# A change to a kernel

A Trainium2 kernel in Tile. Each change is traced through the code before it is run; then its result is given, and at the end why.

## The inputs

The reference program's inputs, by name, type and shape:

~~~text
x: float32 [2, 2048, 512]
ctx_768: float32 [2, 128, 384]
g_xattn: float32 [2]
g_ffn: float32 [2]
L0_xattn_Wq: float32 [512, 512]
L0_xattn_bq: float32 [512]
L0_xattn_Wkv: float32 [1024, 384]
L0_xattn_bkv: float32 [1024]
L0_xattn_Wo: float32 [512, 512]
L0_xattn_bo: float32 [512]
L0_ffn_w_router: float32 [512]
L0_ffn_W_qkv: float32 [1536, 512]
L0_ffn_W_out: float32 [512, 512]
L0_ffn_g1: float32 [512]
L0_ffn_g2: float32 [512]
L0_ffn_W1: float32 [1365, 512]
L0_ffn_W2: float32 [1365, 512]
L0_ffn_W3: float32 [512, 1365]
L1_xattn_Wq: float32 [512, 1024]
L1_xattn_Wk: float32 [384, 1024]
L1_xattn_Wv: float32 [384, 1024]
L1_xattn_Wo: float32 [1024, 512]
L1_xattn_bo: float32 [512]
L1_ffn_w1: float32 [2048, 512]
L1_ffn_conv_w: float32 [2048, 1, 3]
L1_ffn_conv_b: float32 [2048]
L1_ffn_w2: float32 [512, 2048]
~~~

## The kernel

This version passes the check below. Parts that the changes do not touch are left out, as marked.

~~~python
# ... lines 1 to 5 stand in the diff
from concourse.bass import ds, ts
from concourse.masks import make_causal_mask, make_identity
from concourse._compat import with_exitstack
F32 = mybir.dt.float32
BF16 = mybir.dt.bfloat16
AF = mybir.ActivationFunctionType
ALU = mybir.AluOpType
AX = mybir.AxisListType
PSUM = bass.MemoryType.PSUM
P = 128
B, S, D = 2, 2048, 512
NT = B * S // P
TPB = S // P
BLK = 512
TB = BLK // P
NBLK = S // BLK
DC = D // P
M = 128
CC = 384 // P
H = 16
CAP = 256
# ... lines 27 to 29 left out
HC = HID // P
# ... lines 31 to 35 left out
def flamingo_kernel(ctx: ExitStack, tc: tile.TileContext, a: dict, out: bass.AP):
    nc = tc.nc
    const = ctx.enter_context(tc.tile_pool(name="const", bufs=1))
    small = ctx.enter_context(tc.tile_pool(name="small", bufs=4))
    def psum_pool(stack, name, bufs):
        return stack.enter_context(tc.tile_pool(name=name, bufs=bufs, space=PSUM))
    ident = const.tile([P, P], F32, name="ident")
    make_identity(nc, ident)
    identb = const.tile([P, P], BF16, name="identb")
    nc.vector.tensor_copy(identb, ident)
# ... lines 46 to 71 left out
    def ln_stats(tiles, name):
        n = len(tiles)
        st = small.tile([P, n, 6], F32, name=name + "_st", tag="ln_st")
        mv = small.tile([P, n, 2], F32, name=name + "_mv", tag="ln_mv")
        for i, t in enumerate(tiles):
# ... lines 77 to 83 left out
    def transpose_block(pool_ps, tag, tiles, evac):
        for d in range(DC):
            pt = pool_ps.tile([P, BLK], F32, name="ptr", tag=tag)
            for i, t in enumerate(tiles):
                nc.tensor.transpose(pt[:, ts(i, P)], t[:, ts(d, P)], ident)
            evac(d, pt)
    def softmax_rows(sc, n, width, pool, rowpool, out_tile):
        nmx = rowpool.tile([P, n], F32, name="nmx", tag=f"nmx{n}")
        nc.vector.tensor_reduce(nmx, sc, AX.X, ALU.max, negate=True)
        den = rowpool.tile([P, n], F32, name="den", tag=f"den{n}")
        for h in range(n):
            nc.scalar.activation(
                out_tile[:, h, :],
                sc[:, h, :],
                AF.Exp,
                bias=nmx[:, h : h + 1],
# ... lines 100 to 109 left out
    class CrossWeights:
        def __init__(self, L, nE, bias, g, st, side):
            self.L, self.nE, self.bias, self.g = L, nE, bias, g
            E = nE * P
            w = st.enter_context(tc.tile_pool(name=L + "w", bufs=1, side=side))
            self.wq = w.tile([P, DC, E], F32, name=L + "wq")
            self.wo = w.tile([P, nE, D], F32, name=L + "wo")
            self.bo = w.tile([P, D], F32, name=L + "bo")
            self.kT = w.tile([P, B, nE, M], F32, name=L + "kT")
            self.v = w.tile([P, B, E], F32, name=L + "v")
            if bias:
                self.bq = w.tile([P, nE], F32, name=L + "bq")
                self.bk = w.tile([P, nE], F32, name=L + "bk")
        def load_context(self, st, side):
            L, E = self.L, self.nE * P
            wkv = st.enter_context(tc.tile_pool(name=L + "wkv", bufs=1, side=side))
            self.ctxT = wkv.tile([P, CC, B * M], F32, name=L + "ctxT")
# ... lines 127 to 132 left out
            if self.bias:
                self.bv = wkv.tile([P, E], F32, name=L + "bv")
                nc.sync.dma_start(out=self.bv, in_=a[L + "bv"].partition_broadcast(P))
        def load_rest(self):
            L = self.L
# ... lines 138 to 140 left out
        def keys_values(self, mm):
            nE, bias = self.nE, self.bias
            for e in range(nE):
                pk = mm([P, B * M], "pk")
# ... lines 145 to 153 left out
                if bias:
# ... lines 155 to 160 left out
            for b in range(B):
                for n in range(nE * P // 512):
                    pv = mm([P, 512], "pv")
                    for c in range(CC):
                        nc.tensor.matmul(
                            pv,
                            self.ctxT[:, c, ts(b, M)],
# ... lines 168 to 172 left out
                    if bias:
                        nc.vector.tensor_tensor(to, pv, self.bv[:, ts(n, 512)], ALU.add)
                    else:
                        nc.scalar.copy(to, pv)
                    yield
    def cross_attention(
        W, act, hold, ps_mm, ps_sc, ps_o, row, xnT_bufs, ahead, rows_of, after_block, beside,
        after_units=lambda: None,
    ):
        L, nE, bias = W.L, W.nE, W.bias
        E = nE * P
        dh = E // H
        hpc = P // dh
        cpg = 4 // hpc
        scale = 1.0 / math.sqrt(dh)
# ... lines 188 to 202 stand in the diff
                e = grp * cpg + c
                pq = ps_mm.tile([P, BLK], F32, name="pq", tag="mm")
                for d in range(DC):
                    nc.tensor.matmul(
                        pq,
                        W.wq[:, d, ts(e, P)],
                        xnT[:, d, :],
                        start=(d == 0),
                        stop=(d == DC - 1),
                    )
                if bias:
                    nc.scalar.activation(
                        qT[c], pq, AF.Identity, scale=scale, bias=W.bq[:, e : e + 1]
                    )
                else:
                    nc.scalar.activation(qT[c], pq, AF.Copy, scale=scale)
            return qT
        def scores(b, qT, e):
            sc = [ps_sc.tile([P, TB, M], F32, name="sc", tag="sc") for _ in range(hpc)]
            for t in range(TB):
                for h in range(hpc):
                    r = slice(h * dh, (h + 1) * dh)
                    nc.tensor.matmul(
                        sc[h][:, t, :],
                        qT[e % cpg][r, ts(t, P)],
                        W.kT[r, b, e, :],
                        start=True,
                        stop=True,
# ... lines 231 to 237 stand in the diff
            tp = ps_o.tile([P, TB, P], F32, name="tp", tag="o")
            for t in range(TB):
                nc.tensor.transpose(tp[:, t, :], A[:, t, :], ident)
            nc.vector.tensor_copy(AT, tp.rearrange("p t n -> p (t n)"))
        def values(b, AT, OT, grp):
            for c in range(cpg):
                po = ps_o.tile([P, BLK], F32, name="po", tag="o")
                for h in range(hpc):
                    hd = grp * 4 + c * hpc + h
                    nc.tensor.matmul(
                        po[h * dh : (h + 1) * dh, :],
                        W.v[:, b, ts(hd, dh)],
                        AT[c * hpc + h],
                        start=True,
                        stop=True,
                    )
                OT.append(hold.tile([P, BLK], F32, name="OT", tag="OT", bufs=nE + cpg))
                nc.scalar.copy(OT[-1], po)
        def back(n, residual, OT):
# ... lines 257 to 262 stand in the diff
                    nc.tensor.matmul(
                        pp,
                        OT[e][:, ts(i, P)],
                        W.wo[:, e, :],
                        start=(e == 0),
                        stop=(e == nE - 1),
                    )
                    if e == nE // 2 - 1:
                        yield
                nc.vector.scalar_tensor_tensor(t, pp, W.g, t, ALU.mult, ALU.add)
                if i == TB - 1:
                    after_block(n, tiles)
# ... lines 275 to 314 stand in the diff
    score = selp.tile([P, NT], F32, name="score")
    xs = [selp.tile([P, D], F32, name=f"xs{i}") for i in range(4)]
    x1_d = [dramp.tile([S, D], F32, name=f"x1_d{b}") for b in range(B)]
    x_d = [dramp.tile([S, D], F32, name=f"x_d{b}") for b in range(B)]
    idx = selp.tile([P, 4], mybir.dt.uint32, name="idx")
    place = selp.tile([P, TPB, 2], BF16, name="place")
    for k, pat in ((0, [[1, TPB]]), (1, [[0, TPB]])):
# ... lines 322 to 331 left out
    s2 = ExitStack()
    keepp = s2.enter_context(tc.tile_pool(name="keepp", bufs=1))
    g1 = keepp.tile([P, DC], F32, name="g1")
    g2 = keepp.tile([P, DC], F32, name="g2")
# ... lines 336 to 343 left out
    def selected_pools(st):
        return (
            st.enter_context(tc.tile_pool(name="sel_act", bufs=1)),
            st.enter_context(tc.tile_pool(name="sel_row", bufs=4)),
        )
    def rms_rows(tiles, gcol, dst, mm, pool, r=None):
        hn = [pool.tile([P, D], F32, name="hn", tag="hn", bufs=2) for _ in tiles]
        if r is None:
            ss = keepp.tile([P, 2], F32, name="rms_ss", tag="rms_ss", bufs=2)
            for i, t in enumerate(tiles):
# ... lines 354 to 356 left out
        for i, t in enumerate(tiles):
            nc.vector.tensor_scalar(hn[i], t, r[:, i : i + 1], None, ALU.mult)
        yield
        for d in range(0, DC, 2):
            pt = mm([P, 2, CAP], "ptr")
            for k in range(2):
                for i, t in enumerate(hn):
                    nc.tensor.transpose(pt[:, k, ts(i, P)], t[:, ts(d + k, P)], ident)
            for k in range(2):
                nc.vector.tensor_scalar(
                    dst[:, d + k, :], pt[:, k, :], gcol[:, d + k : d + k + 1], None, ALU.mult
                )
            yield
    def selected_attention(b, mm, sc_tile, o_tile, together, pools, bufs):
        pool, row = pools
        rows = xs[2 * b : 2 * b + 2]
        wv = pool.tile([P, DC, D], F32, name="wv2", tag="wvo", bufs=1)
        nc.sync.dma_start(out=wv, in_=row_tiles(a["WqkvT"])[:, :, ds(2 * D, D)])
        def load_qk(c):
            w = pool.tile([P, DC, 2, P], F32, name="wqk", tag="wqk", bufs=bufs)
# ... lines 377 to 381 left out
        wqk = load_qk(0)
        mv, rstd = ln_stats(rows, f"lns{b}")
        yield
        for i, t in enumerate(rows):
# ... lines 386 to 391 left out
        def wide(name):
            return keepp.tile([P, DC, CAP], F32, name=name, tag="wide", bufs=2)
        hT = wide("hT")
        yield from rms_rows(rows, g1, hT, mm, pool, r)
        v2 = pool.tile([P, 2, D], F32, name="v2", tag="v2", bufs=1)
        for i in range(2):
            pv = mm([P, D], "pv2")
            for d in range(DC):
                nc.tensor.matmul(
                    pv, hT[:, d, ts(i, P)], wv[:, d, :], start=(d == 0), stop=(d == DC - 1)
                )
            nc.scalar.copy(v2[:, i, :], pv)
            yield
        wout = pool.tile([P, DC, D], F32, name="wout", tag="wvo", bufs=1)
        nc.sync.dma_start(out=wout, in_=row_tiles(a["WoutT"]))
        OT = wide("OT2")
        def queries_keys(c):
            nonlocal wqk
            qk = []
            for k, name in enumerate(("qc", "kc")):
                pt = mm([P, CAP], name)
                for d in range(DC):
                    nc.tensor.matmul(
                        pt, wqk[:, d, k, :], hT[:, d, :], start=(d == 0), stop=(d == DC - 1)
                    )
                qk.append(pool.tile([P, CAP], F32, name=name, tag=name, bufs=bufs))
                if name == "qc":
# ... lines 419 to 425 stand in the diff
        def probabilities(qc, kc):
            A = pool.tile([P, 4, 3, P], F32, name="A2", tag="A2", bufs=bufs)
            m3 = row.tile([P, 4, 3], F32, name="m3", tag="m3")
            den = row.tile([P, 4, 2], F32, name="den2", tag="den2")
            rden = row.tile([P, 4, 2], F32, name="rden2", tag="rden2")
            for h0 in range(0, 4, together):
                heads = range(h0, h0 + together)
                sc = {h: sc_tile([P, 3, P], "sc2") for h in heads}
                for k, nk in ((0, 1), (1, 2)):
                    for h in heads:
                        r = slice(32 * h, 32 * h + 32)
                        nc.tensor.matmul(
                            sc[h][:, k : k + nk, :],
                            qc[r, ts(k, P)],
                            kc[r, 0 : nk * P],
                            start=True,
                            stop=True,
                        )
                for h in heads:
                    nc.vector.tensor_tensor(A[:, h], sc[h], mask, ALU.add)
                    nc.vector.tensor_reduce(m3[:, h, :], A[:, h], AX.X, ALU.max, negate=True)
                    nc.vector.tensor_tensor(
                        m3[:, h, 1:2], m3[:, h, 1:2], m3[:, h, 2:3], ALU.min
                    )
                    for k, nk in ((0, 1), (1, 2)):
                        nc.scalar.activation(
                            A[:, h, k : k + nk, :],
                            A[:, h, k : k + nk, :],
                            AF.Exp,
                            bias=m3[:, h, k : k + 1],
                            accum_out=den[:, h, k : k + 1],
                        )
                yield
            nc.vector.reciprocal(rden, den)
            for k, to in ((0, A[:, :, 0, :]), (1, A[:, :, 1, :]), (1, A[:, :, 2, :])):
                nc.gpsimd.tensor_tensor(
                    to, to, rden[:, :, k : k + 1].to_broadcast([P, 4, P]), ALU.mult
                )
            return A
        def values(A, c):
            AT = pool.tile([P, 3, 4, P], F32, name="AT2", tag="AT2", bufs=bufs)
            for k in range(3):
                tp = o_tile([P, 4, P], "tp2")
# ... lines 469 to 475 stand in the diff
                    nc.tensor.matmul(
                        po[32 * h : 32 * h + 32, cols],
                        v2[:, kt, ts(c * 4 + h, 32)],
                        AT[:, k, h, :],
                        start=(k < 2),
                        stop=(k != 1),
                    )
            nc.scalar.copy(OT[:, c, :], po)
            yield
# ... lines 485 to 495 stand in the diff
        if behind:
            yield from values(*behind)
        for i in range(2):
            xa[2 * b + i] = keepp.tile([P, D], F32, name="xa", tag="xa", bufs=2)
        for i, t in enumerate(rows):
            pp = mm([P, D], "pp2")
            for c in range(DC):
                nc.tensor.matmul(
                    pp,
                    OT[:, c, ts(i, P)],
                    wout[:, c, :],
                    start=(c == 0),
                    stop=(c == DC - 1),
                )
            nc.scalar.copy(xa[2 * b + i], pp)
# ... lines 511 to 513 left out
        yield from rms_rows(rows, g2, h2T[b], mm, pool)
    AHEAD = 3
    def feed_forward(b, ps_acc, mm, work):
        w13, gT = {}, {}
        acc = [ps_acc.tile([P, D], F32, name=f"acc{i}", tag=f"acc{i}") for i in range(2)]
        def load(f):
            n = min(P, DFF - f * P)
            w1c = wst.tile([P, DC, P], F32, name="w1c", tag="w1c")
# ... lines 522 to 524 left out
            w2c = wst.tile([P, DC, P], F32, name="w2c", tag="w2c")
# ... lines 526 to 543 left out
        for f in range(NF):
            n = min(P, DFF - f * P)
            pu, pw = mm([P, CAP], "pu"), mm([P, CAP], "pw")
            for pt, wt in ((pu, w13[f][0]), (pw, w13[f][1])):
                for d in range(DC):
                    nc.tensor.matmul(
                        pt[:n, :],
# ... lines 551 to 553 left out
                        stop=(d == DC - 1),
                    )
            su = fact.tile([P, CAP], F32, name="su", tag="su")
            nc.scalar.activation(su[:n, :], pu[:n, :], AF.Silu)
            gT[f] = fact.tile([P, CAP], F32, name="gT", tag="gT")
# ... lines 559 to 563 left out
            for w, n in work:
                for _ in range(n):
                    next(w, None)
        down(NF - 1)
        for w, _ in work:
            for _ in w:
                pass
# ... lines 571 to 583 left out
    def raw_pools(st):
        return (
            st.enter_context(tc.tile_pool(name="raw4", bufs=8)),
            st.enter_context(tc.tile_pool(name="tmp4", bufs=2)),
        )
    def ternary(k, mm, raw, tmp):
# ... lines 590 to 592 left out
        for n in range(8):
# ... lines 594 to 603 left out
            wr.append(t)
# ... lines 605 to 608 left out
        tot = mm([P, 8], "wtot")
# ... lines 610 to 616 left out
        for n in range(8):
            q = tmp.tile([P, half], F32, name="wq", tag="wq")
            nc.scalar.activation(q, wr[n], AF.Copy, scale=sw, bias=RND)
# ... lines 620 to 628 left out
                    in_=to.rearrange("p (i m) -> p i m", i=2),
                )
            if n % 2 == 1:
                yield
    router_stack = ExitStack()
# ... lines 634 to 640 stand in the diff
        nc.gpsimd.iota(
            iota_r,
            pattern=[[1, CAP]],
            base=0,
            channel_multiplier=0,
            allow_small_or_imprecise_dtypes=True,
        )
        w_sum = rp.tile([P, 1], F32, name="w_sum")
        onesb = rp.tile([P, 32], BF16, name="onesb")
        nc.gpsimd.memset(onesb, 1.0)
        pick = rp.tile([P, 4], F32, name="pick")
# ... lines 652 to 661 left out
        after = rp.tile([P, P], F32, name="after")
# ... lines 663 to 670 left out
            channel_multiplier=-1,
        )
        def load_x(n, queue=nc.sync):
            if n < B * NBLK:
                for t in range(n * TB, (n + 1) * TB):
# ... lines 676 to 684 stand in the diff
            b, blk = divmod(n, NBLK)
            t0 = n * TB
            st = small.tile([P, TB, 6], F32, name="ln2_st", tag="ln_st")
            mv = small.tile([P, TB, 2], F32, name="ln2_mv", tag="ln_mv")
            dot = rp.tile([P, TB], F32, name="dot", tag="dot", bufs=2)
            for i in range(TB):
                t = x[t0 + i]
                nc.vector.bn_stats(st[:, i, :], t)
                nc.vector.bn_aggr(mv[:, i, :], st[:, i, :])
                yield
                ws = rp.tile([P, D], F32, name="ws2", tag="ws2", bufs=1)
                nc.vector.scalar_tensor_tensor(
                    ws, t, 1.0, w_router, ALU.mult, ALU.mult, accum_out=dot[:, i : i + 1]
                )
                nc.sync.dma_start(
                    out=x1_d[b][ts(t0 + i - b * TPB, P), :], in_=t
                )
                yield
            rstd = rsqrt(TB, mv[:, :, 1], 1.0, 1e-5, small, "ln2_rstd")
            shift, keep_mul, keep_add = [
                rp.tile([P, TB], F32, name=k, tag=k, bufs=2)
                for k in ("shift", "keep_mul", "keep_add")
            ]
            nc.vector.scalar_tensor_tensor(shift, mv[:, :, 0], -1.0, rstd, ALU.mult, ALU.mult)
            nc.vector.tensor_tensor(dot, dot, rstd, ALU.mult)
            nc.vector.scalar_tensor_tensor(
                score[:, ds(t0, TB)], shift, w_sum, dot, ALU.mult, ALU.add
            )
            nc.vector.tensor_scalar(keep_mul, rstd, gf[0], 1.0, ALU.mult, ALU.add)
            nc.vector.tensor_scalar(keep_add, shift, gf[0], None, ALU.mult)
            for i in range(TB):
                yield
                xo = rp.tile([P, D], F32, name="xo", tag="xo", bufs=2)
                nc.scalar.activation(
                    xo,
                    x[t0 + i],
                    AF.Identity,
                    scale=keep_mul[:, i : i + 1],
                    bias=keep_add[:, i : i + 1],
                )
# ... lines 725 to 731 stand in the diff
            def own(t):
                return score[:, b * TPB + t : b * TPB + t + 1]
            def goes_before(to, t, c0, c1, op):
                nc.vector.tensor_scalar(to, sb[b][:, c0:c1], own(t), None, op)
            def marks():
                return rp.tile([P, S], BF16, name="marks", tag="marks", bufs=4)
            def counted(psum, c, to, m, **kw):
                nc.tensor.matmul(psum[32 * c : 32 * c + 32, to], onesb, m, **kw)
            if blk == 0:
                sb[b] = rp.tile([P, S], F32, name="sb", tag="sb")
                cnt[b] = rp.tile([P, BLK], F32, name="cnt", tag="cnt")
            pb = ps_o.tile([P, BLK], F32, name="pb", tag="o")
            bcast_rows(pb, score[:, ds(b * TPB + blk * TB, TB)], ident)
            nc.scalar.copy(sb[b][:, lo:end], pb)
            yield
            old = []
            for j in range(blk):
                m = marks()
                for i in range(TB):
                    goes_before(m[:, ts(i, BLK)], j * TB + i, lo, end, ALU.is_le)
                    old.append(m[:, ts(i, BLK)])
                    if i % 2:
# ... lines 754 to 760 stand in the diff
                        po, blk, slice(0, BLK), m, start=(i == 0), stop=(i == len(old) - 1)
                    )
                nc.vector.tensor_copy(cnt[b][rows, :], po[rows, :])
                yield
            new, ties = [], []
            for i in range(TB):
                t, m = blk * TB + i, marks()
# ... lines 768 to 770 left out
                    goes_before(m[:, mid:end], t, mid, end, ALU.is_le)
                tie = rp.tile([P, P], BF16, name="tie", tag="tie", bufs=TB)
                nc.vector.scalar_tensor_tensor(
                    tie, sb[b][:, ts(t, P)], own(t), after, ALU.is_equal, ALU.mult
                )
# ... lines 776 to 782 stand in the diff
                    counted(
                        pn, c, slice(0, BLK), m[:, ts(c, BLK)],
                        start=(i == 0), stop=(c < blk and i == TB - 1),
                    )
            for i, m in enumerate(ties):
                counted(pn, blk, ts(i, P), m, start=False, stop=(i == TB - 1))
            if blk == 0:
                nc.vector.tensor_copy(cnt[b][0:32, :], pn[0:32, :])
            else:
                rows = slice(0, 32 * blk + 32)
# ... lines 793 to 798 stand in the diff
                        pr[:, q, :], cnt[b][:, ts(q, P)], pick, start=True, stop=True
                    )
                nc.vector.tensor_scalar(
                    rank[:, ts(b, TPB)].rearrange("p (c q) -> p q c", q=TB),
                    pr, RND, RND, ALU.add, ALU.subtract,
                )
                yield
# ... lines 806 to 816 stand in the diff
                        oh[:, ts(r, P)],
                        place[:, t, :],
# ... lines 819 to 826 stand in the diff
            row = rp.tile([P, 2], F32, name="row_of", tag="row_of")
            nc.vector.scalar_tensor_tensor(
                row, pl[:, :, 0], float(P), pl[:, :, 1], ALU.mult, ALU.add
            )
            nc.vector.tensor_copy(idx[:, ts(b, 2)], row)
# ... lines 832 to 840 left out
            if b == 0:
                for _ in range(4):
                    yield
                mm = in_pool(ps_mm, "mm")
                selecting.append(
                    selected_attention(0, mm, mm, in_pool(ps_o, "o"), 2, sel_pools, 1)
# ... lines 847 to 852 left out
        with ExitStack() as st0:
# ... lines 854 to 860 left out
            with ExitStack() as st1:
                for _ in W0.keys_values(in_pool(psum_pool(st1, "L0_ps0", 2), "kv")):
                    pass
        act = st.enter_context(tc.tile_pool(name="L0_act", bufs=2))
        row = st.enter_context(tc.tile_pool(name="L0_row", bufs=8))
        ps_sc = psum_pool(st, "L0_sc", 4)
        ps_mm = psum_pool(st, "L0_mm", 2)
        def stage1_rows(n):
            tiles = [x[t] for t in range(n * TB, (n + 1) * TB)]
            xn = [act.tile([P, D], F32, name="xn", tag="xn", bufs=TB) for _ in tiles]
# ... lines 871 to 877 stand in the diff
                beside(None)
    sf = ExitStack()
# ... lines 880 to 886 stand in the diff
        mm = in_pool(psum_pool(sp, "s2a_mm", 4), "mm")
        raw = raw_pools(sp)
        feed_forward(
            0,
            psum_pool(sp, "s2a_acc", 1),
            mm,
            [(router_rest(), 4), (ternary(1, mm, *raw), 1)],
        )
    router_stack.close()
    right, right1, right2 = ExitStack(), ExitStack(), ExitStack()
    w4 = right.enter_context(tc.tile_pool(name="w4", bufs=1, side="right"))
    w1q = w4.tile([P, DC, HID], BF16, name="w1q")
    W1 = CrossWeights("L1_", 1024 // P, False, gx[1], right1, "right")
    W1.load_context(right2, "right")
    with ExitStack() as sp:
        ps_o = psum_pool(sp, "s2b_o", 2)
        ps_sc = psum_pool(sp, "s2b_sc", 4)
        mm = in_pool(psum_pool(sp, "s2b_mm", 2), "mm")
        second = selected_attention(
            1, mm, in_pool(ps_sc, "sc"), in_pool(ps_o, "o"), 4, selected_pools(sp), 2
        )
        keys_values = W1.keys_values(mm)
        for k, _ in enumerate(second):
            if k == 2:
                W1.load_rest()
            if k % 3 == 1:
                next(keys_values, None)
        for _ in keys_values:
            pass
    with ExitStack() as sp:
        mm = in_pool(psum_pool(sp, "s2c_mm", 6), "mm")
        raw = raw_pools(sp)
        feed_forward(1, psum_pool(sp, "s2c_acc", 1), mm, [(ternary(0, mm, *raw), 1)])
# ... lines 920 to 931 left out
    h_d = [dramp.tile([P, HC, BLK], F32, name=f"h_d{g}") for g in range(B * NBLK)]
    LAST = B * NBLK - 1
    EARLY = 4
    hq_d = [dramp.tile([P, HC, BLK], BF16, name=f"hq_d{g}") for g in range(EARLY)]
    x3_d = [dramp.tile([S, D], F32, name=f"x3_d{b}") for b in range(B)]
    z_last = const.tile([P, B, HC], F32, name="z_last")
    s4 = ExitStack()
    xr = s4.enter_context(tc.tile_pool(name="xr", bufs=8))
    act4 = s4.enter_context(tc.tile_pool(name="act4", bufs=2))
    row4 = s4.enter_context(tc.tile_pool(name="row4", bufs=4))
    ps_mm = psum_pool(s4, "s34_mm", 3)
    def quant_scale(mx, name, s=None):
        m = row4.tile([P, TB], F32, name=name + "m", tag="qm")
        nc.vector.tensor_scalar(m, mx, 1e-5, None, ALU.max)
        if s is None:
# ... lines 947 to 953 left out
    def quantize_rows(g, tiles):
        xiT[g] = act4.tile([P, DC, BLK], BF16, name="xiT", tag="xiT", bufs=2)
        inv_b[g] = act4.tile([P, BLK], F32, name="inv_b", tag="inv_b", bufs=2)
        mv, rstd = ln_stats(tiles, "ln4")
# ... lines 958 to 962 left out
        for i, o in enumerate(tiles):
            nc.scalar.activation(
                o, o, AF.Identity, scale=rstd[:, i : i + 1], bias=nmr[:, i : i + 1]
# ... lines 966 to 970 left out
        s, inv = quant_scale(mx, "xq")
        nc.vector.tensor_scalar(inv, inv, step[:, 0:1], None, ALU.mult)
        for i, o in enumerate(tiles):
            nc.scalar.activation(o, o, AF.Copy, scale=s[:, i : i + 1], bias=RND)
            q = act4.tile([P, D], BF16, name="xi4", tag="xi4", bufs=TB)
# ... lines 976 to 981 stand in the diff
                nc.tensor.transpose(pt[:, ts(i, P)], q[:, ts(d, P)], identb)
            nc.scalar.copy(xiT[g][:, d, :], pt)
            yield
        pb = ps_mm.tile([P, BLK], F32, name="pb4", tag="mm")
        bcast_rows(pb, inv, ident)
        nc.scalar.copy(inv_b[g], pb)
    carry, ending, kept, act5 = {}, [], [], []
    def convolved(g, c, z):
        cr = carry[g // NBLK]
        ph = ps_mm.tile([P, BLK], F32, name="ph", tag="mm")
        for d in range(DC):
            nc.tensor.matmul(
# ... lines 994 to 997 left out
                stop=(d == DC - 1),
            )
        u = act4.tile([P, BLK + 2], F32, name="u", tag="u", bufs=3)
        nc.gpsimd.tensor_copy(u[:, 0:2], cr[:, c, :])
        nc.vector.tensor_tensor(u[:, 2:], ph, inv_b[g], ALU.mult)
        nc.gpsimd.tensor_copy(cr[:, c, :], u[:, BLK:])
        nc.scalar.activation(
            z, u[:, 1 : BLK + 1], AF.Identity, scale=cw[:, c, 1:2], bias=cb[:, c : c + 1]
        )
        for k in (0, 2):
            nc.vector.scalar_tensor_tensor(
                z, u[:, ds(k, BLK)], cw[:, c, k : k + 1], z, ALU.mult, ALU.add
            )
    def first_half(g):
        if g % NBLK == 0:
            carry[g // NBLK] = act4.tile([P, HC, 2], F32, name="carry", tag="carry")
            nc.gpsimd.memset(carry[g // NBLK], 0.0)
        amax = act4.tile([P, BLK], F32, name="amax", tag="amax", bufs=1)
        for k in range(HC // GC):
            def hidden(pool, **kw):
                return pool.tile([P, GC, BLK], F32, **kw)
# ... lines 1019 to 1022 left out
            if g == LAST:
                kept.append(h)
# ... lines 1025 to 1042 left out
        ending.append(scales_of(g, amax))
        if g % NBLK == NBLK - 1:
            b = g // NBLK
# ... lines 1046 to 1050 left out
    def scales_of(g, amax):
        for _ in range(3 if g != LAST - 1 else HC):
            yield
        pm = ps_mm.tile([P, TB, P], F32, name="pm", tag="mm")
        for i in range(TB):
            nc.tensor.transpose(pm[:, i, :], amax[:, ts(i, P)], ident)
        mx = row4.tile([P, TB], F32, name="mxh", tag="mx4")
        nc.vector.tensor_reduce(mx, pm, AX.X, ALU.max)
        _, inv = quant_scale(mx, "hq", hid_s[:, ts(g, TB)])
        nc.vector.tensor_scalar(hid_f[:, ts(g, TB)], inv, finstep, None, ALU.mult)
        if g < EARLY:
            later.append(integers(g))
    def scales_spread(g):
        pb = ps_mm.tile([P, BLK], F32, name="pb5", tag="mm")
        bcast_rows(pb, hid_s[:, ts(g, TB)], ident)
        s_b = act4.tile([P, BLK], F32, name="s_b", tag="s_b", bufs=1)
        nc.scalar.copy(s_b, pb)
        return s_b
    def integers(g):
        def load(c):
# ... lines 1071 to 1076 stand in the diff
            yield
            nc.vector.tensor_tensor(h, h, s_b, ALU.mult)
            q = act4.tile([P, BLK], BF16, name="hi", tag="hi", bufs=2)
            if c % 2:
                nc.scalar.activation(h, h, AF.Copy, bias=RND)
                nc.scalar.activation(q, h, AF.Copy, bias=-RND)
# ... lines 1083 to 1087 left out
    def advance(q):
        while q and next(q[0], q) is q:
            q.pop(0)
    def beside4(u, share=2):
        for _ in range(share):
            advance(ending)
            advance(stream)
        if u is None or u % 4 != 1:
            advance(later)
    def stage3_done(n, tiles):
        for i, t in enumerate(tiles):
            r = ts(n % NBLK * TB + i, P)
            nc.sync.dma_start(out=x3_d[n // NBLK][r, :], in_=t)
        stream.append(quantize_rows(n, tiles))
        stream.append(first_half(n))
    hold = right1.enter_context(tc.tile_pool(name="L1_hold", bufs=2, side="right"))
    row = s4.enter_context(tc.tile_pool(name="L1_row", bufs=8))
    units = ExitStack()
    act = units.enter_context(tc.tile_pool(name="L1_act", bufs=2))
    def stage3_rows(n):
        def load(pool, **kw):
            tiles = [pool.tile([P, D], F32, **kw) for _ in range(TB)]
            for i, t in enumerate(tiles):
                r = ts(n % NBLK * TB + i, P)
                nc.sync.dma_start(out=t, in_=x_d[n // NBLK][r, :])
            return tiles
        tiles = load(act, name="xf", tag="xf", bufs=TB)
        return tiles, tiles, lambda: load(xr, name="x3", tag="x3")
    w5, ps_5, quantizing, ahead = [], [], [], []
    GQ, hq = 2, {}
    next_integers = iter(range(B * NBLK * HC // GQ))
    def row_tile(g, i):
# ... lines 1120 to 1122 left out
        r, p = g % NBLK * BLK + i * P - 1, 0
        if r < 0:
            nc.sync.dma_start(out=t[0:1, :], in_=x3_d[g // NBLK][0:1, :])
            r, p = 0, 1
        nc.sync.dma_start(out=t[p:, :], in_=x3_d[g // NBLK][ds(r, P - p), :])
        return t, r, p
    def second_half_starts():
        units.close()
        w5.append(s4.enter_context(tc.tile_pool(name="w5", bufs=1)))
        w5.append(w5[0].tile([P, HC, D], BF16, name="w2q"))
        nc.sync.dma_start(out=w5[1], in_=w2_d)
        ps_5.append(psum_pool(s4, "s5_o", 4))
        quantizing.extend(quantize_hidden(g) for g in range(2))
        for q in quantizing:
            next(q, None)
        ahead.extend(row_tile(0, i) for i in range(2))
    def quantize_hidden(g):
        hq[g] = []
        def integer_tile():
            pool, bufs = (w5[0], 12) if next(next_integers) % 24 < 12 else (act5[0], 12)
            hq[g].append(pool.tile([P, GQ, BLK], BF16, name="hq", tag="hq", bufs=bufs))
# ... lines 1144 to 1160 left out
        for c in range(HC):
            h = hs.pop(0)
            nc.vector.tensor_tensor(h, h, s_b, ALU.mult)
            q = (integer_tile() if c % GQ == 0 else hq[g][-1])[:, c % GQ, :]
            if c % 4:
                nc.scalar.activation(h, h, AF.Copy, bias=RND)
                nc.scalar.activation(q, h, AF.Copy, bias=-RND)
            else:
                nc.vector.tensor_scalar(q, h, RND, RND, ALU.add, ALU.subtract)
            if c + AHEAD < HC:
                hs.append(load(c + AHEAD))
            if c % 2:
                yield
    cross_attention(
        W1, act, hold, ps_mm, psum_pool(units, "L1_sc", 3), psum_pool(units, "L1_o", 2), row,
# ... lines 1176 to 1178 left out
    act5.append(s4.enter_context(tc.tile_pool(name="act5", bufs=1)))
# ... lines 1180 to 1188 left out
    def last_tokens():
# ... lines 1190 to 1193 left out
        pm = ps_mm.tile([P, B, P], F32, name="pml", tag="mm")
        for b in range(B):
            nc.tensor.transpose(pm[:, b, :], own[:, b : b + 1].to_broadcast([P, P]), ident)
# ... lines 1197 to 1219 left out
    while later:
        advance(later)
    ahead.extend(row_tile(0, i) for i in range(2, TB))
    for g in range(LAST + 1):
        if g == LAST - 1:
            while stream or ending:
                beside4(None)
            last_tokens()
        behind = quantizing[1] if g == 0 else quantize_hidden(g + 1) if g < LAST else iter(())
        for i in range(TB):
            t, r, p = ahead.pop(0)
            down_and_out(
# ... lines 1232 to 1235 left out
                out[ds(g // NBLK * S + r, P - p), :],
                p,
            )
            if g < LAST:
                ahead.append(row_tile(g + 1, i))
            for _ in range(3):
                next(behind, None)
# ... lines 1243 to 1245 left out
def laid_out(i):
    import numpy as np
# ... lines 1248 to 1251 left out
    wkv = np.asarray(i["L0_xattn_Wkv"]).reshape(H, 2, D // H, 384)
    bkv = np.asarray(i["L0_xattn_bkv"]).reshape(H, 2, D // H)
    return {
        "x": con(np.asarray(i["x"]).reshape(B * S, D)),
        "ctxT": con(np.asarray(i["ctx_768"]).reshape(B * M, 384).T),
# ... lines 1257 to 1269 left out
        "g1": col(i["L0_ffn_g1"], DC),
        "g2": col(i["L0_ffn_g2"], DC),
# ... lines 1272 to 1284 left out
def kernel(**inputs):
    import concourse.bacc as _bacc
    from concourse.bass_utils import run_bass_kernel_spmd as _run
# ... lines 1288 to 1299 left out
~~~

## The check

Each version is built for the chip and then run in the instruction-level simulator with its race detector on. The run must end, and the outputs must be finite and agree with the reference within bounds. A version can fail by a data race, a semaphore race, a deadlock, NaN or inf, wrong values, a read of memory that it has not written, or a refusal by the build. The simulator fills memory that was never written with NaN and refuses most reads of bytes that still belong to an earlier tile. Tile gives a tile its slot at its first write; tiles of one tag take their slots in the order in which the code first writes them, while other ready work may be reordered; a deadlock over slots is found when the kernel is built.

## Change 1, to the kernel above

~~~diff
--- before.py
+++ after.py
@@ -1,5 +1,5 @@
 import math
-from contextlib import ExitStack
+from contextlib import ExitStack, nullcontext
 import concourse.bass as bass
 import concourse.tile as tile
 from concourse import mybir
@@ -188,15 +188,20 @@
         if bias:
             nc.vector.tensor_scalar(W.bq, W.bq, scale, None, ALU.mult)
         def front(n):
-            tiles, xn, residual = rows_of(n)
+            tiles, xn, residual[n] = rows_of(n)
             mv, rstd = ln_stats(tiles, L + "ln")
             for i, t in enumerate(tiles):
                 normalize(xn[i], t, mv, rstd, i)
-            xnT = act.tile([P, DC, BLK], F32, name="xnT", tag="xnT", bufs=xnT_bufs)
-            transpose_block(
-                ps_mm, "mm", xn, lambda d, pt: nc.scalar.copy(xnT[:, d, :], pt)
-            )
-            return residual, xnT
+            yield
+            yield
+            xnT[n] = act.tile([P, DC, BLK], F32, name="xnT", tag="xnT", bufs=xnT_bufs)
+            for d in range(DC):
+                pt = ps_mm.tile([P, BLK], F32, name="ptr", tag="mm")
+                for i, t in enumerate(xn):
+                    nc.tensor.transpose(pt[:, ts(i, P)], t[:, ts(d, P)], ident)
+                nc.scalar.copy(xnT[n][:, d, :], pt)
+                if d % 2:
+                    yield
         def queries(xnT, grp):
             qT = [act.tile([P, BLK], F32, name="qT", tag="qT", bufs=3) for _ in range(cpg)]
             for c in range(cpg):
@@ -231,7 +236,7 @@
                     )
             return sc
         def probabilities(sc):
-            A = act.tile([P, TB, M], F32, name="A", tag="A", bufs=4)
+            A = act.tile([P, TB, M], F32, name="A", tag="A", bufs=5)
             softmax_rows(sc, TB, M, act, row, A)
             return A
         def transposed(A, AT):
@@ -257,6 +262,7 @@
             tiles = residual()
             for t in tiles:
                 tc.keep_in_program_order(nc.gpsimd.tensor_tensor(t, t, W.bo, ALU.add))
+            yield
             for i, t in enumerate(tiles):
                 pp = ps_mm.tile([P, D], F32, name="pp", tag="mm")
                 for e in range(nE):
@@ -275,40 +281,45 @@
                 yield
         N = B * NBLK
         residual, xnT = {}, {}
-        residual[0], xnT[0] = front(0)
+        for _ in front(0):
+            pass
         next_qT = queries(xnT[0], 0)
-        As, AT, OT, out_of = {}, {}, {}, iter(())
-        for U in range(N * H + 12):
-            n, u = divmod(U, H)
-            if n < N:
-                grp, t = divmod(u, 4)
-                if t == 0:
-                    qT = next_qT
-                if u % hpc == 0:
-                    sc = scores(n // NBLK, qT, u // hpc)
-                As[U] = probabilities(sc[u % hpc])
-                if u == ahead and n + 1 < N:
-                    residual[n + 1], xnT[n + 1] = front(n + 1)
-                if t == 1 and grp < 3:
-                    next_qT = queries(xnT[n], grp + 1)
-                elif t == 1 and n + 1 < N:
-                    next_qT = queries(xnT[n + 1], 0)
-            V = U - 2
-            if 0 <= V < N * H:
-                AT[V] = act.tile([P, BLK], F32, name="AT", tag="AT", bufs=6)
-                transposed(As.pop(V), AT[V])
-            V = U - 4
-            if 0 <= V < N * H and V % 4 == 3:
-                n, grp = divmod(V // 4, 4)
-                if grp == 0:
-                    OT[n] = []
-                values(n // NBLK, [AT.pop(i) for i in range(V - 3, V + 1)], OT[n], grp)
-                if grp == 3:
-                    out_of = back(n, residual.pop(n), OT.pop(n))
-                    if n == N - 1:
-                        after_units()
-            next(out_of, None)
-            beside(u)
+        As, AT, OT, out_of, rows_for = {}, {}, {}, iter(()), iter(())
+        with nullcontext() if bias else tc.manual_schedule(engines={mybir.EngineType.PE}):
+            for U in range(N * H + 15):
+                n, u = divmod(U, H)
+                V = U - 3
+                if 0 <= V < N * H:
+                    AT[V] = act.tile([P, BLK], F32, name="AT", tag="AT", bufs=6)
+                    transposed(As.pop(V), AT[V])
+                next(out_of, None)
+                V = U - 5
+                if 0 <= V < N * H and V % 4 == 3:
+                    m, grp = divmod(V // 4, 4)
+                    if grp == 0:
+                        OT[m] = []
+                    values(m // NBLK, [AT.pop(i) for i in range(V - 3, V + 1)], OT[m], grp)
+                    if grp == 3:
+                        out_of = back(m, residual.pop(m), OT.pop(m))
+                        if m == N - 1:
+                            after_units()
+                if n < N:
+                    grp, t = divmod(u, 4)
+                    if u == ahead - 2 and n + 1 < N:
+                        rows_for = front(n + 1)
+                    if u >= ahead - 2:
+                        next(rows_for, None)
+                    if t == 0:
+                        qT = next_qT
+                    if t == 1 and grp < 3:
+                        next_qT = queries(xnT[n], grp + 1)
+                    elif t == 1 and n + 1 < N:
+                        next_qT = queries(xnT[n + 1], 0)
+                beside(u)
+                if n < N:
+                    if u % hpc == 0:
+                        sc = scores(n // NBLK, qT, u // hpc)
+                    As[U] = probabilities(sc[u % hpc])
     sel_stack = ExitStack()
     selp = sel_stack.enter_context(tc.tile_pool(name="selp", bufs=1))
     rank = selp.tile([P, NT], F32, name="rank")
@@ -419,7 +430,7 @@
                     nc.vector.tensor_scalar(qk[-1], pt, 1.0 / math.sqrt(D // H), None, ALU.mult)
                 else:
                     nc.scalar.copy(qk[-1], pt)
-                yield
+            yield
             if c + 1 < DC:
                 wqk = load_qk(c + 1)
             return qk
@@ -469,7 +480,8 @@
                 for h in range(4):
                     nc.tensor.transpose(tp[:, h, :], A[:, h, k, :], ident)
                 (nc.scalar.copy if k == 2 else nc.vector.tensor_copy)(AT[:, k], tp)
-                yield
+                if k:
+                    yield
             po = o_tile([P, CAP], "po2")
             for k, cols, kt in ((0, ds(0, P), 0), (1, ds(P, P), 0), (2, ds(P, P), 1)):
                 for h in range(4):
@@ -485,11 +497,12 @@
         qk, behind = (yield from queries_keys(0)), None
         for c in range(DC):
             A = yield from probabilities(*qk)
+            if c + 1 < DC:
+                qk = yield from queries_keys(c + 1)
+            yield
             if bufs == 1:
                 yield from values(A, c)
-            if c + 1 < DC:
-                qk = yield from queries_keys(c + 1)
-            if bufs > 1:
+            else:
                 if behind:
                     yield from values(*behind)
                 behind = A, c
@@ -634,7 +647,7 @@
     xres = router_stack.enter_context(tc.tile_pool(name="xres", bufs=3 * TB, side="right"))
     rp = router_stack.enter_context(tc.tile_pool(name="router", bufs=1, side="right"))
     ps_o = psum_pool(router_stack, "L0_o", 2)
-    x, pending, selecting = {}, [], []
+    x, arriving, pending, selecting = {}, [], [], []
     with ExitStack() as st:
         w_router = rp.tile([P, D], F32, name="w_router")
         iota_r = rp.tile([P, CAP], F32, name="iota_r")
@@ -676,9 +689,9 @@
                     x[t] = xres.tile([P, D], F32, name="x", tag="x")
                     queue.dma_start(out=x[t], in_=x_in[t])
         def beside(u):
-            for _ in range(2):
-                while pending and next(pending[0], pending) is pending:
-                    pending.pop(0)
+            for queue in (arriving, arriving, pending, pending):
+                while queue and next(queue[0], queue) is queue:
+                    queue.pop(0)
             for q in selecting:
                 next(q, None)
         def router(n, tiles):
@@ -725,7 +738,7 @@
                 nc.sync.dma_start(out=x_d[b][ts(t0 + i - b * TPB, P), :], in_=xo)
             load_x(n + 3)
             yield
-            yield from ranks(b, blk)
+            pending.append(ranks(b, blk))
         sb, cnt = {}, {}
         def ranks(b, blk):
             lo, end = blk * BLK, (blk + 1) * BLK
@@ -754,7 +767,8 @@
                         yield
             rows = slice(32 * blk, 32 * blk + 32)
             if old:
-                yield
+                for _ in range(3):
+                    yield
                 po = ps_o.tile([P, BLK], F32, name="old", tag="o")
                 for i, m in enumerate(old):
                     counted(
@@ -776,7 +790,8 @@
                 new.append(m)
                 ties.append(tie)
                 yield
-            yield
+            for _ in range(3):
+                yield
             pn = ps_o.tile([P, BLK], F32, name="new", tag="o")
             for i, m in enumerate(new):
                 for c in range(blk + 1):
@@ -793,6 +808,7 @@
                 nc.vector.tensor_tensor(cnt[b][rows, :], pn[rows, :], cnt[b][rows, :], ALU.add)
             yield
             if blk == NBLK - 1:
+                yield
                 pr = ps_o.tile([P, TB, NBLK], F32, name="pr", tag="o")
                 for q in range(TB):
                     nc.tensor.matmul(
@@ -806,11 +822,7 @@
                 yield from gather(b)
         def gather(b):
             pi = [ps_o.tile([P, 2], F32, name=f"pi{r}", tag="o") for r in range(2)]
-            for t in range(TPB):
-                oh = rp.tile([P, CAP], BF16, name="oh", tag="oh", bufs=3)
-                nc.vector.tensor_scalar(
-                    oh, iota_r, rank[:, b * TPB + t : b * TPB + t + 1], None, ALU.is_equal
-                )
+            def found(t, oh):
                 for r in range(2):
                     nc.tensor.matmul(
                         pi[r],
@@ -819,8 +831,18 @@
                         start=(t == 0),
                         stop=(t == TPB - 1),
                     )
+            ohs = []
+            for t in range(TPB):
+                oh = rp.tile([P, CAP], BF16, name="oh", tag="oh", bufs=8)
+                nc.vector.tensor_scalar(
+                    oh, iota_r, rank[:, b * TPB + t : b * TPB + t + 1], None, ALU.is_equal
+                )
+                ohs.append(oh)
                 if t % 4 == 3:
                     yield
+                    yield
+                    for k in range(t - 3, t + 1):
+                        found(k, ohs[k])
             pl = rp.tile([P, 2, 2], F32, name="pl", tag="pl")
             for r in range(2):
                 nc.vector.tensor_copy(pl[:, r, :], pi[r])
@@ -871,7 +893,7 @@
             return tiles, xn, lambda: tiles
         cross_attention(
             W0, act, act, ps_mm, ps_sc, ps_o, row, 1, 10, stage1_rows,
-            lambda n, tiles: pending.append(router(n, tiles)), beside,
+            lambda n, tiles: arriving.append(router(n, tiles)), beside,
         )
         for q in selecting:
             for _ in q:
@@ -880,7 +902,7 @@
     wst = sf.enter_context(tc.tile_pool(name="wst", bufs=AHEAD))
     fact = sf.enter_context(tc.tile_pool(name="act_ffn", bufs=3))
     def router_rest():
-        while pending:
+        while arriving or pending:
             beside(None)
             yield
     with ExitStack() as sp:
@@ -976,6 +998,8 @@
             nc.vector.tensor_scalar(q, o, RND, 127.0, ALU.subtract, ALU.min)
             xi.append(q)
             yield
+        for _ in range(2):
+            yield
         for d in range(DC):
             pt = ps_mm.tile([P, BLK], BF16, name="pt4", tag="mm")
             for i, q in enumerate(xi):
@@ -1071,6 +1095,8 @@
             h = act4.tile([P, BLK], F32, name="hf", tag="hf", bufs=2)
             nc.sync.dma_start(out=h, in_=h_d[g][:, c, :])
             return h
+        yield
+        yield
         s_b, h = scales_spread(g), load(0)
         for c in range(HC):
             behind = load(c + 1) if c + 1 < HC else None
~~~

### Trace

1. Diff hunk by hunk.
- Import: `nullcontext`.
- `front` becomes a generator storing `residual[n]`, `xnT[n]`. Tags xn/xf, xnT, mm.
- Tag A goes from 4 to 5 bufs.
- `back` gains one `yield` after the bias adds.
- Main loop: transposes lag 3, values lag 5, scores come last, N*H+15 trips. PE is under `manual_schedule` when `bias` is false. Tags AT, OT, sc, o, mm, qT.
- `queries_keys`, `values`, chunk loop: yields move, and `queries_keys(c + 1)` precedes `values`. Tags qc, kc, A2, AT2, wqk.
- `arriving` split from `pending`; `ranks` is queued.
- `ranks`: longer waits before "old", "new", "pr".
- `gather`: one-hots built ahead, oh 3 to 8 bufs, matmuls later.
- `router_rest` tests both queues.
- `quantize_rows` and `integers`: two extra yields each.

2. Does `front` finish before its reader? In stage 1, `ahead` is 10. Trip u=8 creates the generator and traces the normalisation. u=9 passes the second `yield`. u=10 traces d=0,1 and u=11 traces d=2,3. `queries(xnT[n + 1], 0)` is at u=13. The last reader of the old `xnT` is `queries(xnT[n], 3)` at u=9, so the single slot is released before u=10. Block 0 is exhausted before `queries(xnT[0], 0)`. At n=N-1 the finished generator gives None. Stage 3's `ahead` and `xnT_bufs` are on left-out lines; completion falls at u=ahead+1, in time for any `ahead` up to 12.

3. A and AT slots. A[U] is written at the end of trip U and transposed at the start of U+3, so at most three or four are live in five slots. At trip U, AT[U-3] is written before values read U-8..U-5. Live tiles are U-8..U-3, six in six. AT[U-2] next trip takes U-8's slot, whose reader is already traced. The first group: AT[0..3] at U=3..6, values at U=8. Last: V=N*H-1 at U=N*H+4.

4. OT slots, `bufs=nE + cpg`. `back` is created at u=4 of the next block, so its k-th `next` comes at u=4+k. k=1 does the adds, k=2 and 3 row tile 0, and k=8 traces the first half of row tile 3 at u=12. The next block's values come at u=8 (stage 3: tiles 9 and 10 of 10) and at u=12, which need the slots of OT e=0,1. `next(out_of, None)` stands above `values` in the trip, and its half covers e=0..3, so their last reads are traced first. For an nE of 4 the half covers e=0,1 and one slot is needed. That closes even with PE order fixed. The last `back` gets nexts at N*H+5..N*H+14: k=9 stores row tile 3, and the range ends exactly at N*H+14.

5. Question: can fixed PE order in stage 3 deadlock over PSUM? `L1_sc` has 3 slots and `hpc` is 2. `scores` at even u wants two; the previous pair is read by `probabilities` at U-2 and U-1, both earlier. qT has 3 slots with `cpg` 2. At t=1 two are allocated, one free and one held by qT[0], read by scores at t=0. qT[1] serves scores at t=2 and keeps its slot. "o" has two slots, each drained by a copy whose AT or OT target is free by steps 3 and 4.

6. The "mm" tag has 3 slots. `pp` is held across its mid `yield` while `ptr` and `ph` pass. Each printed one of those is emptied by a copy in its own step, so the other two slots turn over without `pp`'s second half. Slots come from a free pool, not strict rotation. Lines 1025 to 1042 are left out.

7. `amax` has one buffer, and `scales_of(LAST - 1)` waits HC steps before its PE transposes. Could `first_half(LAST)` enter the PE order first? `stage3_done(LAST)` is called at U=N*H+13, so only trips 13 and 14 advance it under the fixed order, about four steps of `quantize_rows`. `first_half(LAST)` starts after the `with` ends. Closed. Other blocks wait 3 steps, and `quantize_rows` is now longer than before.

8. `second_half_starts` closes `units` at N*H+4. All transposes ended at N*H+2, scores earlier, and the last values call precedes it in that trip. The remaining `back` uses hold, mm and xr.

9. Routers. `router(0)` joins `arriving` at n=1, u=13. Printed code has 8 + 4 yields before `load_x(n + 3)`, two steps a trip, so `load_x(3)` falls near n=2, u=3. `front(3)` reads x at n=2, u=8. `ranks` runs only after its own block's `score` write. `ranks` calls stay first-in first-out, so single-slot `sb` and `cnt` pass from b=0 to b=1 after their readers.

10. marks has 4 slots. blk=3 holds three old tiles, read by the "old" matmuls before the new ones; four new are read before the next call. oh: at most four of eight are unread. `pi` takes both "o" slots from `found(0)` to the `pl` copy, while attention asks for "o". Its remaining one-hots need only `rank` and `iota_r`, and stage 1 presumably has bias and leaves PE free, so they are reordered ahead. `found` for t=12..15 is traced before the copy.

11. Selected attention. With `bufs` 1, qc/kc of c+1 overwrite after `probabilities(c)` has read them; A2 of c is read by `values` before `probabilities(c + 1)`. With 2, A2 holds c and c-1. Two sc tiles beside a held `pp` in stage 1 rely on reordering, and `pp`'s second half does not depend on them.

12. `while arriving or pending` cannot end early, since `ranks` is appended before the router leaves. `integers` starts later, but `while later` drains it, and `integers(0)` and `(1)` are many blocks ahead of `quantizing`.

13. Space: A adds 2048 bytes and oh 5 × 512 = 2560 per partition. The total cannot be formed from printed lines. No operand changes engine or memory.

14. The riskiest access is OT's reuse at u=12 with PE in program order, closed by `next(out_of, None)` standing above `values`. Residual risks are space, the left-out stage 3 arguments and unseen PE work under fixed order, the last as a deadlock. The forecast is a pass.

Verdict before the run: it passes the check (chance of passing: 71 in 100).

### Result

The version passed the check.

## Why change 1 passed

A near version deadlocked:

~~~text
DeadlockException: Deadlock detected!
Tile wout_4254 (needed by I-4255, InstDMACopy from kernel.py::417) is waiting for a slot of tag 'wvo' of pool 'sel_act' (bufs=1); all of that tag's slots are held by wv2_3921.
Tile wqk_4304 (needed by I-4305, InstDMACopy from kernel.py::389) is waiting for a slot of tag 'wqk' (without tag= or offset=, a tile's tag is its name) of pool 'sel_act' (bufs=1); all of that tag's slots are held by wqk_3923.
Tile tp_3707 (needed by I-3708, InstMatmult from kernel.py::245) is waiting for a slot of tag 'o' of pool 'L0_o' (bufs=2); all of that tag's slots are held by pi0_3646, pi1_3647.
[cut]
~~~

From that version to this one:

~~~diff
--- before.py
+++ after.py
@@ -1,4 +1,4 @@
 import math
-from contextlib import ExitStack
+from contextlib import ExitStack, nullcontext
 import concourse.bass as bass
 import concourse.tile as tile
@@ -286,5 +286,5 @@
         next_qT = queries(xnT[0], 0)
         As, AT, OT, out_of, rows_for = {}, {}, {}, iter(()), iter(())
-        with tc.manual_schedule(engines={mybir.EngineType.PE}):
+        with nullcontext() if bias else tc.manual_schedule(engines={mybir.EngineType.PE}):
             for U in range(N * H + 15):
                 n, u = divmod(U, H)
~~~

The tightest place is the "o" tag of `L0_o` in stage 1, which has two slots. `gather` takes both for `pi` and keeps them until the `pl` copies. That copy needs `found` for all 16 values of t, and `gather` yields twice before each group of four. In those yields the attention loop traces `transposed` and `values`, which ask for "o" as well.

The near version held PE to program order for every call. A transpose into `tp` then stood ahead of later `found` matmuls. It needed a slot held by `pi`, and `pi` could be freed only after matmuls queued behind it. The message names this pair: `tp_3707` waits for tag 'o' while `pi0_3646, pi1_3647` hold it. The waits for 'wvo' and 'wqk' likely follow from the same stuck PE order.

The differing line is `with nullcontext() if bias else tc.manual_schedule(engines={mybir.EngineType.PE}):`. It leaves PE unfixed where `bias` is true, so ready `found` matmuls may pass a transpose that waits for its slot. The rule stands under the check: other ready work may be reordered, and a deadlock over slots is found at build. The message shows such a deadlock. W1 is built with `False` and keeps the fixed order, but `router_stack.close()` comes before W1 is built, so `gather` is not in its loop.

On a chip. No chip run of this version is shown, and a pass in the simulator leaves that open.

The trace in hindsight. Step 10 decided it: `pi` takes both "o" slots and a free PE lets the rest of `gather` go ahead. It rested on a guess, "presumably has bias", since the construction of W0 is left out; the printed `L0_xattn_bkv` supports it, and the near deadlock with this pass settles it: W1 has `False`, so with a false `bias` for W0 too the two versions would build the same kernel.

Step 6 is false in "emptied by a copy": `ph` is read by `nc.vector.tensor_tensor(u[:, 2:], ph, inv_b[g], ALU.mult)`, still in its own step, so the closure stands.

Step 14 names OT reuse as the riskiest access, yet the near run failed on "o". The pass settles the open doubts on space and on the left-out stage 3 arguments as far as this check goes.

To carry over. When an engine's order is fixed to program order around interleaved generators, look for a tile group that fills its tag and stays held across a yield, and check whether that engine then meets another request for the tag before the work that frees it.
